# A change to a kernel

A Trainium2 kernel in raw Bass. Each change is traced through the code before it is run; then its result is given, and at the end why.

## The inputs

The reference program's inputs, by name, type and shape:

~~~text
L0_attn_input_states: float32 [2, 512, 512]
L0_attn_in_proj_w: float32 [18560, 512]
L0_attn_conv_w: float32 [10240, 1, 4]
L0_attn_conv_b: float32 [10240]
L0_attn_dt_bias: float32 [128]
L0_attn_A_log: float32 [128]
L0_attn_D: float32 [128]
L0_attn_norm_w: float32 [8192]
L0_attn_out_w: float32 [512, 8192]
L0_ffn_w1: float32 [1376, 512]
L0_ffn_w3: float32 [1376, 512]
L0_ffn_w2: float32 [512, 1376]
L0_ffn_lora_A1: float32 [16, 512]
L0_ffn_lora_B1: float32 [1376, 16]
L0_ffn_lora_A3: float32 [16, 512]
L0_ffn_lora_B3: float32 [1376, 16]
L0_ffn_lora_A2: float32 [16, 1376]
L0_ffn_lora_B2: float32 [512, 16]
~~~

## The kernel

This version passes the check below. Parts that the changes do not touch are left out, as marked.

~~~python
from contextlib import ExitStack
import concourse.bass as bass
from concourse import mybir
F32 = mybir.dt.float32
F32R = mybir.dt.float32r
ALU = mybir.AluOpType
ACT = mybir.ActivationFunctionType
P = 128
BATCH, SEQ, HID = 2, 512, 512
TOK = BATCH * SEQ
KT = HID // P
HEADS, HDIM, GROUPS = 128, 64, 8
GH = HEADS // GROUPS
GCH = GH * HDIM
CT = GCH // P
INTER = HEADS * HDIM
CHUNKS = TOK // P
SC = SEQ // P
# ... lines 19 to 30 left out
SQ = 32
QUADS = P // SQ
# ... lines 33 to 36 left out
TILE_ORDER = [t for s in SLOT_TILES for t in s]
TILES = len(TILE_ORDER)
# ... lines 39 to 52 left out
KINDS = 3
# ... lines 54 to 57 left out
STACK = 3 * 2 * RANK
# ... lines 59 to 79 left out
ACT_CDEC = (8, 15)
def some(n):
    return not isinstance(n, int) or n > 0
def up_part(i):
    return i // UP_TILES, i % UP_TILES // 2, i % 2
def rows_of(m):
    return P if m < FT - 1 else FLAST
def build(nc, x_in, wp_in, ow_in, wdt_in, par_in, dt_bias_in, a_log_in,
          w1_in, w3_in, w2_in, la_in, lb_in, l2_in, out):
# ... lines 89 to 95 stand in the diff
            return ctx.enter_context(nc.sbuf_tensor(name, shape, dt))
        def sem(name):
            return ctx.enter_context(nc.semaphore(name))
        x_h, x_l = sb("x_h", [P, KT, TOK], F32R), sb("x_l", [P, KT, TOK], F32R)
        acc = sb("acc", [P, CHUNKS, HID])
        ident, ones = sb("ident", [P, P]), sb("ones", [P, 1])
        ident_r = sb("ident_r", [P, P], F32R)
        minus_half, eps = sb("minus_half", [P, 1]), sb("eps", [P, 1])
        cdecT = sb("cdecT", [P, CHUNKS])
# ... lines 105 to 113 left out
        def under(name, shape):
            with nc.sbuf_tensor(name, shape, F32) as t:
                return t
        sgT = under("sgT", [P, BATCH, CT, SEQ])
        sgT_r = sc("sgT_r", [P, BATCH, CT, SEQ], F32R)
        x_ch = under("x_ch", [P, BATCH, CT, SEQ])
        x_chr = sc("x_chr", [P, BATCH, CT, SEQ], F32R)
        ow_h = sc("ow_h", [P, CT, HID], F32R)
        ow_raw = under("ow_raw", [P, CT, HID])
        ow_l = sc("ow_l", [P, CT, HID], F32R)
        w_h = sc("w_h", [P, WRING, PIECE], F32R)
        w_raw = under("w_raw", [P, WRING, PIECE])
        w_l = sc("w_l", [P, WRING, PIECE], F32R)
        bcT = under("bcT", [P, BATCH, 2, SEQ])
        bcTr = sc("bcTr", [P, BATCH, 2, SEQ], F32R)
        decay = sc("decay", [P, GH, P])
# ... lines 130 to 135 stand in the diff
        xw_l = sc("xw_l", [P, GCH], F32R)
        state = sc("state", [P, GCH])
        y = under("y", [P, CT, P])
# ... lines 139 to 144 stand in the diff
        cdec = sc("cdec", [P, BATCH, GH, SC])
        par = sc("par", [P, BATCH, NPAR])
        scan_ctx.close()
        ffn_ctx = ctx
        def fb(name, shape, dt=F32):
            return ffn_ctx.enter_context(nc.sbuf_tensor(name, shape, dt))
        hidden_0a, hidden_1a = fb("hidden_0a", [P, CT, SEQ]), fb("hidden_1a", [P, CT, SEQ])
        hidden_0b = fb("hidden_0b", [P, FT - CT, SEQ])
        lbT = fb("lbT", [P, FFN], F32R)
# ... lines 154 to 162 left out
        w2_raw = under("w2_raw", [P, W2RING, 512])
# ... lines 164 to 198 left out
        colsT = [t[:, h * 512:(h + 1) * 512] for t in (xw, state) for h in range(2)]
# ... lines 200 to 206 left out
        MIDDLE = (GROUPS - 1) * CHUNKS + SC - 1
        def total_of(K):
            return xt[1][:, 0:1] if K == MIDDLE else cbb[:, 2 * P:2 * P + 1]
# ... lines 210 to 244 left out
        x_l_ready = sem("x_l_ready")
# ... lines 246 to 253 left out
        wl_ready = sem("wl_ready")
        owh_ready = sem("owh_ready")
        owl_ready = sem("owl_ready")
        pj_done = sem("pj_done")
        tap0_ready = sem("tap0_ready")
        tap_step = sem("tap_step")
        conv_ready = sem("conv_ready")
        silu_done = sem("silu_done")
        gate_done = sem("gate_done")
# ... lines 263 to 269 stand in the diff
        st_done = sem("st_done")
        out_done = sem("out_done")
        ss_done = sem("ss_done")
        decay_seen = sem("decay_seen")
        mask_ready = sem("mask_ready")
        exp_ready = sem("exp_ready")
        s_ready = sem("s_ready")
        xdt_ready = sem("xdt_ready")
        xw_ready = sem("xw_ready")
# ... lines 279 to 325 left out
        def tile_no(u, i):
            return u * TILES + i
# ... lines 328 to 342 left out
        def ahead(g, b, i, lead):
            gu, bu = following(g, b)
            if i + lead < TILES:
                return gu, bu, i + lead
            gu, bu = following(gu, bu)
            return gu, bu, i + lead - TILES
        def ahead_is(last, b, i, lead):
            return not last or (b == 0 and i + lead < TILES)
        def slot(last, k):
            b, c = k // SC, k % SC
            return [] if last and b == 1 else [FIRST_TILE[c] + n for n in range(len(SLOT_TILES[c]))]
        def up_no(i):
            return UP_FIRST + i
        def hidden_no(b, m):
            return b * FT + m
        def next_chunk(last, g, k):
            if k + 1 < CHUNKS:
# ... lines 360 to 376 stand in the diff
                sp.dma_start(w_raw[:, i % WRING, :], wp_in[gu, TILE_ORDER.index(tile_at(2 * gu + bu, i))]).then_inc(w_loaded[i % WRING], 16)
            def load_next_w(g, last, b, i):
                if ahead_is(last, b, i, WRING):
                    gu, bu = following(g, b)
                    sp.wait_ge(pj_done, tile_no(2 * gu + bu, i) + 1)
                    load_w(*ahead(g, b, i, WRING))
            def load_ow(g, js):
                if some(g):
                    sp.wait_ge(out_done, g * 2 * CHUNKS - 1 + js[0] // OW_EARLY)
# ... lines 386 to 393 left out
            def load_decay(g, k, q):
                src = rows_dram[k].rearrange("(n h) t -> n (h t)", h=QH)[g * QUARTERS + q]
                sp.dma_start(decay[:, quarter(q), :].rearrange("p h t -> p (h t)"),
                             src.unsqueeze(0).broadcast_to([P, QH * P])).then_inc(decay_loaded[q], 16)
            def load_ec(g, k):
                for a in range(2):
                    src = ecum_dram[k, a].rearrange("(g n) t -> g (n t)", g=GROUPS)[g]
                    sp.dma_start(ec[a * HDIM:(a + 1) * HDIM, :, :].rearrange("p n t -> p (n t)"),
                                 src.unsqueeze(0).broadcast_to([HDIM, CT * P])).then_inc(ec_loaded, 16)
# ... lines 403 to 419 stand in the diff
                             ncumT[:, seq(b)].rearrange("p (c t) -> p c t", c=SC)).then_inc(rows_stored, 16)
            def store_ecum(b):
                for a in range(2):
                    dst = ecum_dram.rearrange("c a m t -> a m c t")[a, :, b * SC:(b + 1) * SC, :]
                    src = ecumT[a:P:2, seq(b)].rearrange("p (c t) -> p c t", c=SC)
                    sp.dma_start(dst, src).then_inc(ecum_stored, 16)
            x_t = x_in.rearrange("(c p) n -> c p n", p=P)
            for c in range(CHUNKS):
                sp.dma_start(acc[:, c, :], x_t[c]).then_inc(x_loaded[c], 16)
# ... lines 429 to 439 left out
            def refill(i):
                sp.wait_ge(pj_done, i + 1)
                load_w(0, (i + WRING) // TILES, (i + WRING) % TILES)
            def store_cols(b, ks):
                for k in ks:
                    n = b * KINDS + k
                    sp.wait_ge(cols_out, n + 1)
                    dst = cols_dram.rearrange("g b p (k n) -> b k p g n", k=KINDS)[b, k]
                    sp.dma_start(dst, colsT[n % 4].rearrange("p (g n) -> p g n", g=GROUPS)).then_inc(cols_stored[n % 4], 16)
# ... lines 449 to 486 left out
            for i in range(15, TILES - 1):
# ... lines 488 to 509 left out
            def last_chunk(k):
                K = LAST * CHUNKS + k
                if k < CHUNKS - 1:
                    fetch_x(LAST, k + 1)
# ... lines 514 to 516 left out
                    if k == SC:
                        sp.wait_ge(x_stored[1], stored_no(K + 1))
                    sp.wait_ge(z_scaled, n_across(LAST, k + 1))
                    load_ec(LAST, k + 1)
                    if k == SC + 1:
                        store_x(LAST, k + 2)
# ... lines 523 to 535 left out
            def body(g, last):
                for k in range(CHUNKS):
# ... lines 538 to 544 left out
                    if c == 0:
                        gu, bu = following(g, b)
                        if some(K):
# ... lines 548 to 550 left out
                    if c < SC - 1:
                        fetch_x(gn, kn)
                    if k == 0:
                        if some(g):
                            load_next_w(g - 1, False, 1, TILES - 1)
                            load_ow(g, range(OW_EARLY, OW_EARLY + 2))
                        else:
                            refill(TILES - 1)
# ... lines 559 to 564 left out
                    if c == 0 and some(K):
                        sp.wait_ge(x_stored[1], stored_no(K + 1))
                    if more and kn % SC > 0:
                        if some(n_across(gn, kn)):
                            sp.wait_ge(z_scaled, n_across(gn, kn))
                        load_ec(gn, kn)
                    if c == 0 and k > 0:
                        load_next_w(g, last, b - 1, TILES - 1)
                    elif c > 0 and tiles:
                        load_next_w(g, last, b, tiles[0] - 1)
                    first = not some(K)
                    if not first:
                        load_next_w(g, last, b, tiles[0])
# ... lines 578 to 584 stand in the diff
                        load_next_w(g, last, b, i)
                    if c == SC - 1:
                        store_x(gn, kn + 1)
                    if k == CHUNKS - 1:
                        load_ow(g + 1, range(OW_EARLY))
                    if last and k == SC - 1:
                        first_up()
            body(0, False)
            for g in range(1, GROUPS - 1):
                body(g, False)
            body(GROUPS - 1, True)
            sp.wait_ge(out_done, 2 * KEND)
# ... lines 597 to 608 left out
        def _(pool):
# ... lines 610 to 633 left out
            def weigh_x(g, k):
                b, c = k // SC, k % SC
                if c == SC - 1:
                    return
                K = g * CHUNKS + k
                pool.wait_ge(xdt_ready, K + 1)
                if not (isinstance(g, int) and K == 0):
                    pool.wait_ge(st_done, n_state(g, k))
                else:
# ... lines 643 to 651 stand in the diff
                b, c = k // SC, k % SC
                if c == SC - 1:
                    return
                pool.wait_ge(xw_h_ready, n_state(g, k) + 1)
                pool.tensor_tensor(xw_l[:, :], xw[:, :], xw_h[:, :].bitcast(F32), ALU.subtract).then_inc(xw_l_ready, 1)
# ... lines 657 to 663 stand in the diff
            def square_sum(g, k):
                K = g * CHUNKS + k
                pool.wait_ge(sq_ready, K + 1)
                pool.tensor_tensor(y[:, 0:4, :], y[:, 0:4, :], y[:, 4:8, :], ALU.add).then_inc(sum_step, 1)
                pool.wait_ge(sum_step, 2 * K + 1)
                pool.tensor_tensor(y[:, 0:2, :], y[:, 0:2, :], y[:, 2:4, :], ALU.add).then_inc(sum_step, 1)
                pool.wait_ge(sum_step, 2 * K + 2)
                pool.tensor_tensor(y[:, 0, :], y[:, 0, :], y[:, 1, :], ALU.add).then_inc(sum_ready, 1)
            def inverse_root(g, k):
# ... lines 673 to 680 left out
            for n in range(LEAD + TILES):
                if n == LEAD + TILES - 1:
                    weigh_x(0, 0)
                w_low(0, n // TILES, n % TILES)
# ... lines 685 to 737 left out
            def body(g, last):
                for k in range(CHUNKS):
# ... lines 740 to 766 left out
                    if some(g * CHUNKS + k):
# ... lines 768 to 801 left out
        def _(act):
# ... lines 803 to 806 left out
            def w_high(gu, bu, i):
                s, u = i % WRING, 2 * gu + bu
                act.wait_ge(w_loaded[s], (u * (TILES // WRING) + i // WRING + 1) * 16)
# ... lines 810 to 853 left out
                act.wait_ge(mask_ready, (g * CHUNKS + k) * QUARTERS + q + 1)
                for h in range(q * QH, (q + 1) * QH):
                    last = act.activation(decay[:, h, :], decay[:, h, :], ACT.Exp, bias=cols[:, b, CUM, c, h:h + 1], scale=-1.0)
                last.then_inc(exp_ready, 1)
            def copy_b(g, k):
                K = g * CHUNKS + k
                act.wait_ge(mt_done, K + 1)
                act.activation(b_tok_h[:, :], cbb[:, P:2 * P], ACT.Copy).then_inc(b_tok_ready, 1)
            def xw_high(g, k):
# ... lines 863 to 868 stand in the diff
                act.wait_ge(g_ready, K + 1)
                if some(K):
                    act.wait_ge(out_done, 2 * K)
                act.activation(gT_h[:, :, :], sgT[:, b, :, tok(c)], ACT.Copy).then_inc(gTh_ready, 1)
            def square(g, k):
                K, b, c = g * CHUNKS + k, k // SC, k % SC
                act.wait_ge(g_ready, K + 1)
                if some(K):
                    act.wait_ge(ss_done, K)
                act.activation(y[:, :, :], sgT[:, b, :, tok(c)], ACT.Square, scale=GCH ** -0.5).then_inc(sq_ready, 1)
# ... lines 879 to 913 left out
            for i in range(TILES - 1):
# ... lines 915 to 920 left out
                if i < TILES - 2:
                    w_high(0, (i + LEAD) // TILES, (i + LEAD) % TILES)
# ... lines 923 to 953 left out
            drain(0, 0, TILES - 1)
# ... lines 955 to 990 left out
            def last_chunk(k):
                pairs = LAST_PAIRS[k]
                if k == SC:
# ... lines 994 to 999 left out
                    gate(LAST, 1, TILES - 1)
# ... lines 1001 to 1047 left out
            def body(g, last):
                for k in range(CHUNKS):
# ... lines 1050 to 1092 left out
                    first = not some(g * CHUNKS + k)
                    if first:
# ... lines 1095 to 1100 left out
                    if first:
                        tile(tiles[2:3])
                    copy_b(gn, kn)
                    if k == 0:
                        if not first:
                            ow_high(g, OW_EARLY)
                        ow_high(g, OW_EARLY + 1)
                    if not first:
                        tile(tiles[1:2])
                    exps(gn, kn, 0)
                    if k == 0:
                        if not first:
# ... lines 1113 to 1121 left out
                    if not first:
                        tile(tiles[3:-1])
                    exps(gn, kn, 3)
                    if first:
# ... lines 1126 to 1137 left out
            act.wait_ge(out_done, 2 * KEND)
# ... lines 1139 to 1156 left out
        def _(dve):
# ... lines 1158 to 1176 left out
            def norm_low(k, c):
                dve.wait_ge(x_h_ready, k * CHUNKS + c + 1)
                dve.tensor_tensor(x_l[:, :, tok(c)], norm_bank(k, c)[:, :].rearrange("p (k t) -> p k t", k=KT),
                                  x_h[:, :, tok(c)].bitcast(F32), ALU.subtract).then_inc(x_l_ready, 1)
# ... lines 1181 to 1251 left out
                    dve.scalar_tensor_tensor(out=conv(bu, t)[:, s:], in0=bank_of(u, i)[:, 0:SEQ - s], scalar=w,
                                             in1=conv(bu, t)[:, s:], op0=ALU.mult, op1=ALU.add
                                             ).then_inc(conv_ready if s == TAPS - 1 else tap_step, 1)
            def ow_low(g, j):
                dve.wait_ge(owh_ready, g * CT + j + 1)
                dve.scalar_tensor_tensor(out=ow_l[:, j, :], in0=ow_raw[:, j, :], scalar=par[:, 0, NORM0 + j:NORM0 + j + 1],
                                         in1=ow_h[:, j, :].bitcast(F32), op0=ALU.mult, op1=ALU.subtract).then_inc(owl_ready, 1)
            def scale_x(g, k):
                K, b, c = g * CHUNKS + k, k // SC, k % SC
# ... lines 1261 to 1267 stand in the diff
                    dve.wait_ge(in_done, K * QUARTERS)
                    if (k - 1) % SC < SC - 1:
                        dve.wait_ge(xw_ready, n_state(*((g, k) if k else (g - 1, CHUNKS))))
                if on_pe(K):
                    for h in range(2):
                        last = dve.tensor_tensor(per_head(xdt[:, half(h)]), per_head(xt[h][:, :]),
# ... lines 1274 to 1280 stand in the diff
                    by = dts[:, a, :].unsqueeze(2).unsqueeze(3).broadcast_to([P, CT, QUADS // 2, SQ])
                    last = dve.tensor_tensor(xd[:, a, :, :, :], xs[:, a, :, :, :], by, ALU.mult)
                last.then_inc(xdt_ready, 1)
# ... lines 1284 to 1289 stand in the diff
                    dve.wait_ge(st_done, n_state(g, k - 2))
                if c == SC - 1:
                    dve.wait_ge(st_done, n_state(g, k - 1))
                dve.transpose(x_sq_of(k).rearrange("p b n t -> p n b t"), x_ch[:, b, :, tok(c)]).then_inc(x_turned, 1)
            def scores(g, k, q):
                K = g * CHUNKS + k
                if q == 0:
                    dve.wait_ge(b_tok_ready, K + 1)
                    dve.tensor_tensor(b_tok_l[:, :], cbb[:, P:2 * P], b_tok_h[:, :].bitcast(F32), ALU.subtract).then_inc(b_low_ready, 1)
                dve.wait_ge(exp_ready, K * QUARTERS + q + 1)
                d = decay[:, quarter(q), :]
                dve.tensor_tensor(d, d, cbb[:, 0:P].unsqueeze(1).broadcast_to([P, QH, P]), ALU.mult).then_inc(s_ready, 1)
# ... lines 1302 to 1320 left out
            def gated(g, k):
                K, b, c = g * CHUNKS + k, k // SC, k % SC
                if c == 0:
                    dve.wait_ge(gate_done, gate_no(2 * g + b, CT))
                    if K == 0:
                        dve.wait_ge(early_gates, EARLY_GATES // 2)
                dve.wait_ge(y_ready, K + 1)
                for h in range(2):
                    s = sgT[:, b, h * 4:h * 4 + 4, tok(c)]
                    dve.tensor_tensor(s, yb[h][:, :].rearrange("p (n t) -> p n t", n=4), s, ALU.mult
                                      ).then_inc(g_ready if h else g_half, 1)
# ... lines 1332 to 1339 left out
            def add_state(g, k):
                c = k % SC
                if c == SC - 1:
                    return
                dve.wait_ge(st_done, n_state(g, k) + 1)
                if c > 0:
                    dve.wait_ge(state_faded, n_fade(g, k) + 1)
                if isinstance(g, int) and g == 0 and k == 0:
                    dve.wait_ge(cols_stored[2], 16)
                    dve.wait_ge(cols_stored[3], 16)
                for h in range(2):
                    if c > 0:
                        last = dve.tensor_tensor(state[:, half(h)], state[:, half(h)], xt[h][:, :], ALU.add)
                    else:
                        last = dve.tensor_copy(state[:, half(h)], xt[h][:, :])
                last.then_inc(state_ready, 1)
            def mean_square(g, k):
                K = g * CHUNKS + k
                dve.wait_ge(ss_done, K + 1)
                dve.tensor_scalar(mean_sq[:, :], total_of(K), EPS, None, ALU.add).then_inc(mean_ready, 1)
            def accumulate(g, k):
                K = g * CHUNKS + k
                dve.wait_ge(out_done, 2 * K + 2)
                dve.wait_ge(rstd_ready, K + 1)
                dve.scalar_tensor_tensor(out=acc[:, k, :], in0=ob[:, :], scalar=rstd[:, 0:1], in1=acc[:, k, :],
                                         op0=ALU.mult, op1=ALU.add).then_inc(acc_ready, 1)
            def copy_cols(b):
                for k in range(KINDS):
# ... lines 1368 to 1372 left out
                    dst = colsT[m % 4].rearrange("p (g c h) -> p g c h", g=GROUPS, c=SC)
                    dve.tensor_copy(dst, src).then_inc(cols_out, 1)
            for i in range(TILES):
# ... lines 1376 to 1390 left out
            for q in range(QUARTERS):
                scores(0, 0, q)
# ... lines 1393 to 1420 left out
                dve.tensor_tensor(w2_full[m], w2_full[m], (cbb, ob)[m % 2][0:r, :], ALU.add).then_inc(merged, 1)
            def hid_low(m):
                r = rows_of(m)
                dve.wait_ge(hid_h_ready, m + 1)
                for b in range(BATCH):
                    last = dve.tensor_tensor(hid_l[0:r, m % FHID, seq(b)], hidden[b][m][0:r, :],
                                             hid_h[0:r, m % FHID, seq(b)].bitcast(F32), ALU.subtract)
                last.then_inc(hid_l_ready, 1)
            def last_chunk(k):
# ... lines 1430 to 1438 stand in the diff
                    lb_low()
                    low_low(0)
                    for q in range(QUARTERS):
                        scores(LAST, k + 1, q)
                    gate_up(pairs[0])
                    return
                gate_up(pairs[0] - 1)
                fade(LAST, k)
                add_skip(LAST, k)
                add_state(LAST, k)
                mean_square(LAST, k - 1)
                gated(LAST, k)
                if k == SC + 1:
                    turn_x(LAST, k + 2)
                if k < CHUNKS - 1:
                    scale_x(LAST, k + 1)
                accumulate(LAST, k - 1)
# ... lines 1456 to 1460 left out
                if k < CHUNKS - 1:
                    for q in range(QUARTERS):
                        scores(LAST, k + 1, q)
                    gate_up(pairs[1])
                    norm_low(1, k - 1)
                else:
# ... lines 1467 to 1469 left out
                    mean_square(LAST, k)
                    accumulate(LAST, k)
# ... lines 1472 to 1475 left out
            def body(g, last):
                for k in range(CHUNKS):
# ... lines 1478 to 1486 left out
                        last_chunk(k)
                        continue
                    late = last and c == SC - 1
                    before = (g, k - 1) if k else (g - 1, CHUNKS - 1)
                    first = not some(g * CHUNKS + k)
                    if late:
                        norm_apply(1, 0)
                        norm_apply(1, 1)
# ... lines 1495 to 1504 stand in the diff
                        gated(g, k)
                    if c == 1:
                        turn_x(g, k + 2)
                    if c == SC - 1:
                        turn_x(gn, kn + 2)
                    if late:
                        norm_low(1, 0)
                        norm_low(1, 1)
                        accumulate(*before)
                        turn_x(gn, kn + 1)
# ... lines 1515 to 1517 left out
                        for q in range(QUARTERS):
                            scores(gn, kn, q)
                        mean_square(g, k)
                        norm_low(1, 2)
                        accumulate(g, k)
                        norm_moments(1, c)
                        continue
                    taps_of(tiles[:1])
# ... lines 1526 to 1536 stand in the diff
                        if first:
                            fade(gn, kn)
                    if last and c == SC - 2:
                        norm_moments(1, 0)
                        norm_moments(1, 1)
                    taps_of(tiles[1:2])
                    if k == 0 and not first:
# ... lines 1544 to 1550 stand in the diff
                    if k == 0:
                        scale_across(gn, kn)
                        for j in range(OW_EARLY + 2, CT):
                            ow_low(g, j)
                        scores(gn, kn, 0)
                        scores(gn, kn, 1)
                    scores(gn, kn, 2)
                    if k == 0:
                        scores(gn, kn, 3)
                    taps_of(tiles[3:-1])
                    if k > 0:
                        scores(gn, kn, 3)
# ... lines 1563 to 1579 left out
        def _(pe):
            def split_product(dst, terms, more=False, opens=True):
                for k, (wh, wl, xh, xl) in enumerate(terms):
                    pe.matmul(dst, wh, xh, start=(opens and k == 0), stop=False)
                    pe.matmul(dst, wh, xl, start=False, stop=False)
                    last = pe.matmul(dst, wl, xh, start=False, stop=(k == len(terms) - 1 and not more))
                return last
            def norm_transpose(k, c):
                pe.wait_ge(xn_ready, k * CHUNKS + c + 1)
# ... lines 1589 to 1595 stand in the diff
                    pe.wait_ge(gate_done, gate_no(2 * GROUPS - 1, CT) - 1)
                if k == 1 and c > SC:
                    pe.wait_ge(x_l_ready, CHUNKS + c)
                for q in range(KT):
                    last = pe.transpose(norm_bank(k, c)[:, tok(q)].bitcast(F32R), normed(k, c, y_r, sgT_r)[:, q, :], ident_r[:, :])
                last.then_inc(xnT_psum, 1)
            def project(gu, bu, i):
                u = 2 * gu + bu
                first = isinstance(u, int) and u == 0
                s = i % WRING
                pe.wait_ge(wl_ready, tile_no(u, i) + 1)
                if first and FIRST_WIDE <= i < FIRST_WIDE + 2:
                    pe.wait_ge(x_l_ready, i + 3)
                else:
                    back = 4 if first and i >= 2 * FIRST_WIDE or isinstance(u, int) and u == 1 and i < 2 else 2
                    if first and FIRST_WIDE + 2 <= i < 2 * FIRST_WIDE:
                        back = 4
                    tu, ti = (u, i - back) if i >= back else (u - 1, TILES + i - back)
                    if some(ti + 1) and (not first or i >= back):
                        kind, t = tile_at(tu, ti)
                        if kind == "c":
                            pe.wait_ge(conv_ready, conv_no(tu, t) + 1)
                        else:
                            pe.wait_ge(gate_done, gate_no(tu, t) + 1)
                split_product(bank_of(u, i)[:, :], [(w_h[:, s, tok(q)], w_l[:, s, tok(q)], x_h[:, q, seq(bu)], x_l[:, q, seq(bu)])
                                                for q in range(KT)]).then_inc(pj_done, 1)
            def turn_x(g, k):
# ... lines 1623 to 1630 stand in the diff
                for n in range(CT):
                    last = pe.transpose(xt_r[n // 4][:, tok(n % 4)], x_chr[:, b, n, tok(c)], ident_r[:, :])
                last.then_inc(tx_done, 1)
            def match(g, k):
                K, b, c = g * CHUNKS + k, k // SC, k % SC
                if some(K):
                    pe.wait_ge(s_ready, K * QUARTERS)
                if some(K - 1):
                    pe.wait_ge(mean_ready, K - 1)
                pe.transpose(cbb[:, P:2 * P].bitcast(F32R), bcTr[:, b, 0, tok(c)], ident_r[:, :])
                pe.matmul(cbb[:, 0:P], bcT[:, b, 0, tok(c)], bcT[:, b, 1, tok(c)], start=True, stop=True).then_inc(mt_done, 1)
            def inside(g, k):
                K, c = g * CHUNKS + k, k % SC
                pe.wait_ge(xdt_ready, K + 1)
                if c > 0:
                    pe.wait_ge(z_scaled, n_across(g, k) + 1)
                elif some(K):
# ... lines 1648 to 1672 left out
            def new_state(g, k):
# ... lines 1674 to 1678 left out
                if some(n_state(g, k)):
                    pe.wait_ge(state_ready, n_state(g, k))
                if on_pe(K):
                    pe.wait_ge(xdt_ready, K + 1)
                if g == GROUPS - 1 and k in (SC, CHUNKS - 2):
                    pe.wait_ge(x_l_ready, CHUNKS + k - 1)
                if K == MIDDLE + 1:
# ... lines 1686 to 1689 left out
            def out_half(g, k, part):
# ... lines 1691 to 1701 left out
                if part == 0:
                    pe.wait_ge(gTh_ready, K + 1)
                    if some(K):
# ... lines 1705 to 1709 left out
                if k == 0:
                    low_rows()
                    pe.wait_ge(owl_ready, g * CT + OW_EARLY * (part + 1))
                    last = low_weights()
                else:
                    low_weights()
                    last = low_rows()
                last.then_inc(out_done, 1)
            def square_total(g, k):
# ... lines 1719 to 1725 stand in the diff
            def step_product(b):
                dst = dt_bank[b][:, :]
                pe.wait_ge(x_h_ready, SC * (b + 1))
                for q in range(KT):
                    pe.matmul(dst, wdt_h[:, tok(q)], x_h[:, q, seq(b)], start=(q == 0), stop=False)
                pe.wait_ge(wdt_l_ready, 1)
                for q in range(KT):
                    pe.matmul(dst, wdt_l[:, tok(q)], x_h[:, q, seq(b)], start=False, stop=False)
                pe.wait_ge(x_l_ready, SC * (b + 1))
                for q in range(KT):
                    last = pe.matmul(dst, wdt_h[:, tok(q)], x_l[:, q, seq(b)], start=False, stop=(q == KT - 1))
# ... lines 1737 to 1755 left out
            for i in range(TILES):
                project(0, 0, i)
# ... lines 1758 to 1766 left out
            project(0, 1, 0)
            pe.wait_ge(cols_out, KINDS * BATCH)
            turn_x(0, 0)
            LAST = GROUPS - 1
            KEND = GROUPS * CHUNKS
            def low_product(b):
                dst, rank = low_bank[b][0:STACK, :], [slice(q * STACK, (q + 1) * STACK) for q in range(KT)]
                pe.wait_ge(x_h_ready, CHUNKS + SC * (b + 1))
                for q in range(KT):
                    pe.matmul(dst, la_h[:, rank[q]], x_h[:, q, seq(b)], start=(q == 0), stop=False)
                    pe.matmul(dst, la_l[:, rank[q]], x_h[:, q, seq(b)], start=False, stop=False)
                pe.wait_ge(x_l_ready, CHUNKS + SC * (b + 1))
                for q in range(KT):
                    last = pe.matmul(dst, la_h[:, rank[q]], x_l[:, q, seq(b)], start=False, stop=(q == KT - 1))
# ... lines 1781 to 1798 left out
                b, m, w = up_part(i)
                pe.wait_ge(low_l_ready, 2 * b + 2)
                pe.matmul(pj[w][0:rows_of(m), :], lb[m], low[b][w], start=False, stop=True).then_inc(pj_done, 1)
            def second_lora(m):
                if m >= 2:
                    pe.wait_ge(merged, m - 1)
                pe.matmul((cbb, ob)[m % 2][0:rows_of(m), :], a2[m], b2, start=True, stop=True).then_inc(lora_psum, 1)
            def last_chunk(k):
                t = 2 * LAST_PAIRS[k][0]
# ... lines 1808 to 1816 stand in the diff
                    pe.wait_ge(la_l_ready, 1)
                    pe.wait_ge(gate_done, gate_no(2 * GROUPS - 1, CT))
                    low_product(0)
                    out_half(LAST, k, 0)
                    up(t, False)
                    pe.wait_ge(lb_l_ready, 1)
                    up_lora(t)
                    up(t + 1)
                    out_half(LAST, k, 1)
                    up(t + 2)
                    up(t + 3)
                elif k < CHUNKS - 1:
# ... lines 1829 to 1851 left out
            def body(g, last):
                for k in range(CHUNKS):
# ... lines 1854 to 1857 left out
                    def projects(ii):
                        for i in ii:
                            project(gu, bu, i)
                    if last and b == 1:
                        last_chunk(k)
                        continue
                    first = not some(g * CHUNKS + k)
                    if first:
                        projects(tiles[1:2])
                    inside(g, k)
                    if first:
# ... lines 1869 to 1878 stand in the diff
                        projects(tiles[:1])
# ... lines 1880 to 1886 stand in the diff
                        match(gn, kn)
                    if c == SC - 1:
                        if not last:
                            projects(tiles[1:])
                        out_half(g, k, 0)
                        if last:
                            norm_transpose(1, 2)
                            square_total(g, k)
                        out_half(g, k, 1)
# ... lines 1896 to 1902 stand in the diff
                    if k == 0:
                        projects(tiles[-1:])
                        out_half(g, k, 1)
                    else:
                        out_half(g, k, 1)
                        projects(tiles[-1:])
            body(0, False)
            for g in range(1, GROUPS - 1):
                body(g, False)
# ... lines 1912 to 1948 left out
def kernel(**inputs):
# ... lines 1950 to 1964 left out
    wp = np.stack([(wx if kind == "c" else wg)[:, t] for kind, t in TILE_ORDER], axis=1)
# ... lines 1966 to 2005 left out
    args = [nc.dram_tensor(k, v.shape, mybir.dt.from_np(v.dtype), kind="ExternalInput").ap() for k, v in arrays.items()]
    args.append(nc.dram_tensor("out", (TOK, HID), F32, kind="ExternalOutput").ap())
# ... lines 2008 to 2010 left out
~~~

## The check

Each version is built for the chip and then run in the instruction-level simulator with its race detector on. The run must end, and the outputs must be finite and agree with the reference within bounds. A version can fail by a data race, a semaphore race, a deadlock, NaN or inf, wrong values, a read of memory that it has not written, or a refusal by the build. The simulator fills memory that was never written with NaN and refuses most reads of bytes that still belong to an earlier tile. The race detector takes semaphore waits and drains, with what follows from them, as order. Queue order serves between TensorE's matmuls and transposes, except in the row-tile case below; on another engine it does not order a compute instruction's write after an earlier compute instruction's read, whatever the distance. It also counts as data races, when nothing orders them, two engines on one PSUM bank and 32-partition quadrant, reads included; two matmuls from different row tiles of one tiling mode into one bank and quadrant; and two Pool instructions in which different Q7 cores both read or both write the same 16 partitions, the cores being counted from each operand's start partition. A wait on an engine's compute instruction covers its earlier compute instructions. Most reads of SBUF or PSUM bytes last written under another tensor's name are refused, padding included.

## Change 1, to the kernel above

~~~diff
--- before.py
+++ after.py
@@ -89,7 +89,7 @@
     rows_dram = nc.dram_tensor("cum_scratch", (CHUNKS, HEADS, P), F32, kind="Internal").ap()
     ecum_dram = nc.dram_tensor("ecum_scratch", (CHUNKS, 2, HEADS // 2, P), F32, kind="Internal").ap()
     cols_dram = nc.dram_tensor("cols_scratch", (GROUPS, BATCH, P, UNIT_COLS), F32, kind="Internal").ap()
-    xt_dram = nc.dram_tensor("xt_scratch", (2, P, GCH), F32, kind="Internal").ap()
+    xt_dram = nc.dram_tensor("xt_scratch", (SC, P, GCH), F32, kind="Internal").ap()
     cdec_dram = nc.dram_tensor("cdec_scratch", (BATCH, GROUPS, GH * SC), F32, kind="Internal").ap()
     with ExitStack() as ctx:
         def sb(name, shape, dt=F32):
@@ -130,6 +130,7 @@
         ec_sq = under("ec_sq", [P, QUADS, CT, SQ])
         ec = sc("ec", [P, CT, P])
         xdt = sc("xdt", [P, GCH])
+        xh_sq = under("xh_sq", [P, QUADS, CT, SQ])
         xw_h = sc("xw_h", [P, GCH], F32R)
         xw = under("xw", [P, GCH])
         xw_sq = under("xw_sq", [P, QUADS, CT, SQ])
@@ -139,6 +140,7 @@
         y_r = sc("y_r", [P, CT, P], F32R)
         gT_h = sc("gT_h", [P, CT, P], F32R)
         x_rows = under("x_rows", [P, GCH])
+        gT_sq = under("gT_sq", [P, QUADS, CT, SQ])
         gT_l = sc("gT_l", [P, CT, P], F32R)
         b_tok_h, b_tok_l = sc("b_tok_h", [P, P], F32R), sc("b_tok_l", [P, P], F32R)
         cols = sc("cols", [P, BATCH, KINDS, SC, GH])
@@ -263,7 +265,7 @@
         early_gates = sem("early_gates")
         tx_done = sem("tx_done")
         x_turned = sem("x_turned")
-        x_stored = [sem(f"x_stored{n}") for n in range(2)]
+        x_stored = [sem(f"x_stored{n}") for n in range(SC)]
         x_fetched = sem("x_fetched")
         mt_done = sem("mt_done")
         in_done = sem("in_done")
@@ -360,17 +362,17 @@
                 return True, g, k + 1
             return not last, g + 1, 0
         def x_sq_of(k):
-            return ec_sq if k % SC == 1 else xw_sq
+            return (gT_sq, ec_sq, xh_sq, xw_sq)[k % SC]
+        def rows_at(k):
+            return xw if k % SC == 0 else x_rows
         def on_pe(K):
-            return K % SC == 0 or K < SC - 1
-        def pe_no(K):
-            return K + 1 if K < SC - 1 else SC - 1 + K // SC
+            return K < SC - 1
         def moved_no(K):
-            return 1 if K < SC else (SC - 1) * (K // SC - 1) + K % SC + 1
+            return K - SC + 2
         def turned_no(K):
             return moved_no(K) + (0, 1, -1, 0)[K % SC]
         def stored_no(K):
-            return 16 * QUADS * (K // 2 if K % 2 else K // SC)
+            return 16 * QUADS * (K + 1) // SC if K % SC == SC - 1 else 16 * QUADS * (K // SC)
         @block.sync
         def _(sp):
             def load_w(gu, bu, i):
@@ -403,17 +405,18 @@
             def store_x(g, k):
                 K = g * CHUNKS + k
                 sp.wait_ge(x_turned, turned_no(K))
-                dst = xt_dram[K % 2].rearrange("(b t) (c f) -> c t b f", b=QUADS, c=QUADS)
+                dst = xt_dram[K % SC].rearrange("(b t) (c f) -> c t b f", b=QUADS, c=QUADS)
                 for q in range(QUADS):
                     sp.dma_start(dst[q], x_sq_of(k)[q * SQ:(q + 1) * SQ, :, :, :].rearrange("p b n t -> p b (n t)")
-                                 ).then_inc(x_stored[K % 2], 16)
+                                 ).then_inc(x_stored[K % SC], 16)
             def fetch_x(g, k):
                 K = g * CHUNKS + k
                 if on_pe(K):
                     return
-                sp.wait_ge(x_stored[K % 2], stored_no(K))
-                sp.wait_ge(out_done, 2 * (K - 1))
-                sp.dma_start(x_rows[:, :], xt_dram[K % 2]).then_inc(x_fetched, 16)
+                sp.wait_ge(x_stored[K % SC], stored_no(K))
+                if k % SC > 0:
+                    sp.wait_ge(out_done, 2 * (K - 1))
+                sp.dma_start(rows_at(k)[:, :], xt_dram[K % SC]).then_inc(x_fetched, 16)
             def store_rows(b):
                 cs = slice(b * SC, (b + 1) * SC)
                 sp.dma_start(rows_dram[cs].rearrange("c h t -> h c t"),
@@ -578,7 +581,9 @@
                     if c == 1:
                         store_x(g, k + 2)
                     if c == SC - 1:
+                        store_x(gn, kn)
                         store_x(gn, kn + 2)
+                        fetch_x(gn, kn)
                     if k == 0 and not first:
                         load_ow(g, range(OW_EARLY + 2, CT))
                     for i in tiles[2 if first else 1:-1]:
@@ -643,9 +648,7 @@
                     pool.wait_ge(cols_stored[0], 32)
                     pool.wait_ge(cols_stored[1], 32)
                 if c == 2:
-                    pool.wait_ge(x_stored[1], stored_no(K + 1))
-                elif c == 0 and some(K):
-                    pool.wait_ge(x_stored[0], stored_no(K + 2))
+                    pool.wait_ge(x_stored[SC - 1], stored_no(K + 1))
                 pool.tensor_tensor(per_head(xw[:, :]), per_head(xdt[:, :]), spread(cols[:, b, ELAST, c, :], HDIM),
                                    ALU.mult).then_inc(xw_ready, 1)
             def xw_low(g, k):
@@ -657,7 +660,9 @@
             def gT_low(g, k):
                 K, b, c = g * CHUNKS + k, k // SC, k % SC
                 pool.wait_ge(gTh_ready, K + 1)
-                if not on_pe(K + 1):
+                if c == SC - 1 and K < GROUPS * CHUNKS - 1:
+                    pool.wait_ge(x_stored[0], stored_no(K + 1))
+                elif K < GROUPS * CHUNKS - 1 and not on_pe(K + 1):
                     pool.wait_ge(xdt_ready, K + 2)
                 pool.tensor_tensor(gT_l[:, :, :], sgT[:, b, :, tok(c)], gT_h[:, :, :].bitcast(F32),
                                    ALU.subtract).then_inc(gTl_ready, 1)
@@ -863,6 +868,9 @@
                 if k % SC == SC - 1:
                     return
                 act.wait_ge(xw_ready, n_state(g, k) + 1)
+                K = g * CHUNKS + k
+                if k % SC == 0 and some(K):
+                    act.wait_ge(x_stored[2], stored_no(K + 2))
                 act.activation(xw_h[:, :], xw[:, :], ACT.Copy).then_inc(xw_h_ready, 1)
             def gT_high(g, k):
                 K, b, c = g * CHUNKS + k, k // SC, k % SC
@@ -1261,7 +1269,7 @@
                 if c == 0:
                     dve.wait_ge(unit_loaded[b], g * 32 + 32)
                 if on_pe(K):
-                    dve.wait_ge(tx_done, pe_no(K))
+                    dve.wait_ge(tx_done, K + 1)
                 else:
                     dve.wait_ge(x_fetched, 16 * moved_no(K))
                 if not (isinstance(g, int) and K == 0):
@@ -1274,7 +1282,7 @@
                                                  spread(cols[:, b, DT, c, h * 8:h * 8 + 8], HDIM), ALU.mult)
                     last.then_inc(xdt_ready, 1)
                     return
-                xs = x_rows.rearrange("p (a s n t) -> p a n s t", a=2, s=QUADS // 2, n=CT)
+                xs = rows_at(k).rearrange("p (a s n t) -> p a n s t", a=2, s=QUADS // 2, n=CT)
                 xd = xdt.rearrange("p (n a s t) -> p a n s t", n=CT, a=2, s=QUADS // 2)
                 dts = cols[:, b, DT, c, :].rearrange("p (n a) -> p a n", a=2)
                 for a in range(2):
@@ -1284,6 +1292,8 @@
             def turn_x(g, k):
                 K, b, c = g * CHUNKS + k, k // SC, k % SC
                 dve.wait_ge(silu_done, conv_no(2 * g + b, CONV_TILES))
+                if c == 0:
+                    dve.wait_ge(out_done, 2 * (K - 1))
                 if c == 1:
                     dve.wait_ge(z_scaled, n_across(g, k))
                 if c == 2:
@@ -1430,9 +1440,9 @@
                 pairs = LAST_PAIRS[k]
                 if k == SC:
                     add_skip(LAST, k)
-                    add_state(LAST, k)
                     norm_apply(1, k - 1)
                     gated(LAST, k)
+                    add_state(LAST, k)
                     norm_low(1, k - 1)
                     scale_x(LAST, k + 1)
                     scale_across(LAST, k + 1)
@@ -1495,10 +1505,16 @@
                     if k != 1:
                         fade(g, k)
                     add_skip(g, k)
+                    if c == SC - 1:
+                        turn_x(gn, kn)
                     if first:
                         gated(g, k)
                         add_state(g, k)
                         taps_of(tiles[2:3])
+                    elif c == 0:
+                        mean_square(*before)
+                        gated(g, k)
+                        add_state(g, k)
                     else:
                         add_state(g, k)
                         mean_square(*before)
@@ -1526,11 +1542,13 @@
                     if k == 0 and not first:
                         for j in range(OW_EARLY // 2):
                             ow_low(g, j)
+                    if c == SC - 1:
+                        accumulate(*before)
+                        turn_x(gn, kn + 1)
+                        scores(gn, kn, 0)
                     scale_x(gn, kn)
-                    if not first:
+                    if not first and c < SC - 1:
                         accumulate(*before)
-                    if c == SC - 1:
-                        turn_x(gn, kn + 1)
                     if k == 0:
                         for j in range(OW_EARLY + 1 if first else OW_EARLY // 2, OW_EARLY + 2):
                             ow_low(g, j)
@@ -1544,7 +1562,8 @@
                         fade(gn, kn)
                     if k > 0:
                         scale_across(gn, kn)
-                        scores(gn, kn, 0)
+                        if c < SC - 1:
+                            scores(gn, kn, 0)
                         scores(gn, kn, 1)
                     if not first:
                         taps_of(tiles[2:3])
@@ -1589,7 +1608,7 @@
                 if k == 0 and c >= 4:
                     pe.wait_ge(x_l_ready, c - 3)
                 if k == 1 and c == 2:
-                    pe.wait_ge(xdt_ready, (GROUPS - 1) * CHUNKS + SC + 1)
+                    pe.wait_ge(x_l_ready, CHUNKS + 1)
                 if k == 1 and c in (SC, SC + 1):
                     pe.wait_ge(state_ready, n_state(GROUPS - 1, c + 2))
                 if k == 1 and c == SC - 1:
@@ -1623,8 +1642,6 @@
                 K, b, c = g * CHUNKS + k, k // SC, k % SC
                 if c == 0:
                     pe.wait_ge(silu_done, conv_no(2 * g + b, CONV_TILES))
-                if K == MIDDLE + 1:
-                    pe.wait_ge(x_l_ready, CHUNKS + 2)
                 if some(K):
                     pe.wait_ge(xdt_ready, K)
                     pe.wait_ge(state_ready, n_state(g, k))
@@ -1719,7 +1736,7 @@
                 K = g * CHUNKS + k
                 pe.wait_ge(sum_ready, K + 1)
                 if K == MIDDLE:
-                    pe.wait_ge(xdt_ready, K + 2)
+                    pe.wait_ge(x_l_ready, CHUNKS + 2)
                 pe.matmul(total_of(K), y[:, 0, :], ones[:, :], start=True, stop=True).then_inc(ss_done, 1)
             pe.wait_ge(const_ready, 1)
             pe.wait_ge(turn_ready, 1)
@@ -1808,9 +1825,10 @@
                 inside(LAST, k)
                 if k > SC:
                     square_total(LAST, k - 1)
+                if k == SC:
+                    project(LAST, 1, TILES - 1)
                 new_state(LAST, k)
                 if k == SC:
-                    project(LAST, 1, TILES - 1)
                     match(LAST, k + 1)
                     norm_transpose(1, k - 1)
                     across(LAST, k + 1)
@@ -1869,10 +1887,15 @@
                         projects(tiles[2:3])
                     if not first:
                         square_total(*((g, k - 1) if k else (g - 1, CHUNKS - 1)))
+                    late_state = c == 0 and not first
+                    if late_state:
+                        projects(tiles[:1])
                     new_state(g, k)
                     if first:
                         projects(tiles[3:4])
-                    if not first:
+                    if late_state:
+                        projects(tiles[1:2])
+                    elif not first:
                         if last and c == SC - 1:
                             norm_transpose(1, 0)
                             norm_transpose(1, 1)
@@ -1880,7 +1903,6 @@
                     if last and c == SC - 1:
                         match(gn, kn)
                         projects(tiles[1:-1])
-                        turn_x(gn, kn)
                     else:
                         if on_pe(gn * CHUNKS + kn):
                             turn_x(gn, kn)
@@ -1896,7 +1918,7 @@
                         continue
                     across(gn, kn)
                     if not first:
-                        projects(tiles[1:3])
+                        projects(tiles[2 if c == 0 else 1:3])
                     out_half(g, k, 0)
                     if not first:
                         projects(tiles[3:-1])
~~~

### Trace

**Step 1. Hunks in order.**
- `xt_dram` grows from 2 to SC=4 slots.
- `xh_sq` lies under `xw_h`. `gT_sq` lies under `gT_l`, as `x_rows` does.
- `x_stored` becomes four semaphores.
- `x_sq_of` gives gT_sq, ec_sq, xh_sq, xw_sq for c=0..3. `rows_at` gives xw for c=0, else x_rows. `on_pe` becomes K<3. `moved_no` is K-2. `turned_no` and `stored_no` follow.
- SP: `store_x` and `fetch_x` are reindexed, and c=0 fetches without the out_done wait. Iterations with c=3 gain `store_x(gn, kn)` and `fetch_x(gn, kn)`.
- Pool: `weigh_x` waits x_stored[3] at c=2 only. `gT_low` waits x_stored[0] at c=3.
- ACT: `xw_high` waits x_stored[2] at c=0.
- DVE: `scale_x` reads `rows_at(k)`. `turn_x` gains a c=0 wait. Accumulate, turn_x, scores, gated and add_state are reordered.
- PE: three x_l_ready edits, project moved before new_state, DVE-side turn for every K>=3, and a late new_state at c=0.

**Step 2. Counting turns.** Chunk 1 turns K=3. Chunk 3 turns 4, then 6, then 5. Chunk 5 turns 7. Chunk 7 turns 8, 10, 9. `turned_no` gives 3→1, 4→2+0=2, 5→3+1=4, 6→4-1=3, 7→5. At the end, chunk 59 turns 60, 62, 61 and last_chunk 5 turns 63. SP stores in that same order, so the counts match.

**Step 3. Store counts.** Each chunk adds 4·16=64. K=3: 64·4//4=64, the first on index 3. K=4, 5 and 6: 64 each. K=7: 128. K=60: 64·15, with stores 4, 8, ..., 60 making 15. K=63: 64·16, also right.

**Step 4. New names and space.** `gT_sq` and `xh_sq` hold 4·8·32·4 = 4096 bytes per partition, equal to `gT_l` and `xw_h` (8·128·4 and 1024·4). No sum grows. The bytes are written by `dve.transpose` under the name from `x_sq_of` before `store_x` reads them, since `sp.wait_ge(x_turned, ...)` stands between. `xw` is written by the fetch under its own name, and `scale_x` reads it as `xw` after x_fetched. DVE reads and writes only SBUF fp32 there, which is legal.

**Step 5. Is gT_sq safe against x_rows and gT_l?** For K=8, `turn_x` waits out_done 14, so chunk 6's matmuls have read gT_l. gT_low(6) had waited xdt_ready 8, so scale_x(7) has read x_rows. gT_low(7) then waits x_stored[0] ≥ stored_no(8)=128 before overwriting gT_sq. All three users are separated.

**Step 6. Is xw free when fetch(8) writes it?** Its last readers belong to chunk 6 (c=2). DVE's add_state(6) waits st_done for that state, and turn_x(8) comes later on DVE. The chain x_turned, store and x_stored[0] leads to the fetch. weigh_x(8) overwrites xw only after `pool.wait_ge(xdt_ready, K + 1)`. Closed by those two waits.

**Step 7. xh_sq and xw_sq.** turn_x(10) waits st_done for all states before chunk 8, so the xw_h of chunk 6 has been read. `act.wait_ge(x_stored[2], stored_no(K + 2))` holds xw_high(8) until store 10 has landed. xw_sq of chunk 7 is guarded in weigh_x(6) by x_stored[3] ≥ 128.

**Step 8. DRAM slots.** Store(K+4) reuses the slot of fetch(K). turn_x(K+4) follows scale_x(K) on DVE, which waited x_fetched. Ordered.

**Step 9. Does x_fetched ever have two fetches open?** All fetches share this one semaphore, and scale_x(K) waits 16·(K-2). The Trainium skill's DMA page says that two DMAs in flight on one semaphore can satisfy the earlier one's wait with the later one's engine completions. So fetch(K+1) must be issued only after scale_x(K)'s wait has passed.
- Fetch(10), c=2: out_done 18 covers out(8). gT_low(8) waited xdt_ready 10, hence scale_x(9). Ordered. Fetch(11) is alike.
- Fetch(8), c=0: it follows turn_x(8), which is after scale_x(7) on DVE. Ordered.
- Fetch(9), c=1: it waits x_stored[1] ≥ stored_no(9) and out_done 16, which is out(7). gT_low(7) has c=3 and now takes only the x_stored[0] branch, with no xdt_ready 9.

**Step 10. Other paths to scale_x(8).** In DVE iteration 7 the new order is `accumulate(*before)`, `turn_x(gn, kn + 1)`, `scores(gn, kn, 0)`, `scale_x(gn, kn)`. The turn of 9 therefore precedes scale_x(8), and x_stored[1] proves nothing about it. accumulate(6), which used to follow scale_x, now precedes it, so its acc_ready gives no such order either. On PE, out_half(7, 1) ends iteration 7, and inside(8), the first printed wait on xdt_ready 9, comes afterwards. match(8) asks only s_ready 32, the scores of chunks 0 to 7. On SP, `fetch_x(gn, kn)` stands in iteration 8 before that iteration's printed load_next_w calls.

Before the change c=0 went through PE, so fetch 9 followed fetch 7, and this pair did not exist.

**Step 11. Hidden lines.** SP lines 548 to 550 (c=0, before the fetch) and the body orders of Pool and ACT are left out. A wait on xdt_ready there would close the gap, but none is printed. The first instance is fetch(4) against fetch(5): scale_x(4) waits 32, while fetch(5) waits out_done 8 and x_stored[1] 64. The increments of fetch(5) have no printed order after that wait.

**Step 12. Deadlock around the new order.** scores(8,0) needs exp_ready and b_tok, from match(8), which PE issues in iteration 7 after s_ready 32 and mean_ready 7. No cycle.

**Step 13. PE and the last group.** At c=0 the projects run as [:1], new_state, [1:2], [2:3], each tile once. DVE matches with gated before add_state. square_total(59) waits x_l_ready 10, and norm_low(1,1) precedes mean_square(59) on DVE. In last_chunk(4), project moves before new_state and DVE's add_state after gated. y_ready comes from add_skip, so there is no circular wait. Some bank choices are left out.

**Step 14. Weighing.** Data buffers are guarded. What stays open is the shared x_fetched: fetch(c=1) has no printed order after scale_x's wait for fetch(c=0), first at K=4 and 5, because the c=3 gT_low has no link to xdt_ready and accumulate moved ahead of scale_x. An order-based detector should report a wait that different increments can meet. A hidden wait could still save it, so the forecast is a semaphore race with real doubt.

Verdict before the run: it fails with a semaphore race (chance of passing: 41 in 100).

### Result

The version passed the check. It also gave the right result on a Trainium2 chip.

## Why change 1 passed

A near version failed with a data race:

~~~text
RaceCondition: Single-core race (core 0)
WRITE(xt_scratch) without proper synchronization with prior op WRITE(xt_scratch) that updates x_stored0 to 16, but this WRITE only waited on x_stored0 >= 0. Both are SDMA packets (numbered per (queue, engine) ring, over the whole run, in the order their producers registered them): prior is packets on HWDGE queue of SP (qSPDynamicHW) engines 0,1,2,3,4,5,6,7,8,9,10,11,12,13,14,15 (#110 on engine 0); current is packets on HWDGE queue of SP (qSPDynamicHW) engines 0,1,2,3,4,5,6,7,8,9,10,11,12,13,14,15 (#114 on engine 0): same ring (engine 0), but no packet from #110 up to (not including) #114 carri [cut]
[cut]
~~~

From that version to this one (the hunks that bear on the fault; 5 others are left out):

~~~diff
--- before.py
+++ after.py
@@ -90,5 +90,5 @@
     ecum_dram = nc.dram_tensor("ecum_scratch", (CHUNKS, 2, HEADS // 2, P), F32, kind="Internal").ap()
     cols_dram = nc.dram_tensor("cols_scratch", (GROUPS, BATCH, P, UNIT_COLS), F32, kind="Internal").ap()
-    xt_dram = nc.dram_tensor("xt_scratch", (2, P, GCH), F32, kind="Internal").ap()
+    xt_dram = nc.dram_tensor("xt_scratch", (SC, P, GCH), F32, kind="Internal").ap()
     cdec_dram = nc.dram_tensor("cdec_scratch", (BATCH, GROUPS, GH * SC), F32, kind="Internal").ap()
     with ExitStack() as ctx:
@@ -266,5 +266,5 @@
         tx_done = sem("tx_done")
         x_turned = sem("x_turned")
-        x_stored = [sem(f"x_stored{n}") for n in range(2)]
+        x_stored = [sem(f"x_stored{n}") for n in range(SC)]
         x_fetched = sem("x_fetched")
         mt_done = sem("mt_done")
@@ -373,5 +373,5 @@
             return moved_no(K) + (0, 1, -1, 0)[K % SC]
         def stored_no(K):
-            return 16 * QUADS * (K // 2 if K % 2 else K // 2 - 1)
+            return 16 * QUADS * (K + 1) // SC if K % SC == SC - 1 else 16 * QUADS * (K // SC)
         @block.sync
         def _(sp):
@@ -406,16 +406,16 @@
                 K = g * CHUNKS + k
                 sp.wait_ge(x_turned, turned_no(K))
-                dst = xt_dram[K % 2].rearrange("(b t) (c f) -> c t b f", b=QUADS, c=QUADS)
+                dst = xt_dram[K % SC].rearrange("(b t) (c f) -> c t b f", b=QUADS, c=QUADS)
                 for q in range(QUADS):
                     sp.dma_start(dst[q], x_sq_of(k)[q * SQ:(q + 1) * SQ, :, :, :].rearrange("p b n t -> p b (n t)")
-                                 ).then_inc(x_stored[K % 2], 16)
+                                 ).then_inc(x_stored[K % SC], 16)
             def fetch_x(g, k):
                 K = g * CHUNKS + k
                 if on_pe(K):
                     return
-                sp.wait_ge(x_stored[K % 2], stored_no(K))
+                sp.wait_ge(x_stored[K % SC], stored_no(K))
                 if k % SC > 0:
                     sp.wait_ge(out_done, 2 * (K - 1))
-                sp.dma_start(rows_at(k)[:, :], xt_dram[K % 2]).then_inc(x_fetched, 16)
+                sp.dma_start(rows_at(k)[:, :], xt_dram[K % SC]).then_inc(x_fetched, 16)
             def store_rows(b):
                 cs = slice(b * SC, (b + 1) * SC)
~~~

The easiest break is in `xt_dram`. At c=3, SP runs `store_x(gn, kn)` and `store_x(gn, kn + 2)` back to back, for example chunks 4 and 6, before `fetch_x(gn, kn)`. Here `xt_dram[K % SC]` puts them in slots 0 and 2.

The near version used `xt_dram[K % 2]` and one `x_stored[K % 2]`, so both went to slot 0. Its message names two writes of `xt_scratch`: the prior one raises `x_stored0` to 16, the later one had waited only for 0. Ring numbers #110 and #114 lie four apart, which fits four DMAs per store; the pair is likely chunk 4's first DMA and chunk 6's first. The deciding rule, a skill page's and the message's, is that one DMA's write is not ordered after an earlier DMA's write on the same queue; a wait for the full semaphore count orders them.

Reuse of a slot comes four chunks later. Chunk 8's store follows SP's own `sp.wait_ge(x_stored[K % SC], stored_no(K))` for chunk 4, at 64. Chunk 4's fetch is covered too: `dve.wait_ge(x_fetched, 16 * moved_no(K))` precedes the turn of chunk 8 on DVE, and the store waits for that turn.

In the kernel before the change chunk 4 was never stored, because `on_pe` held for c=0, so two slots served.

The trace in hindsight. The forecast of step 14 went wrong. The waits listed in step 9 are in the code, but its rule is stricter than needed: the increments of the next fetch are also safe when they are ordered after those that the wait counted. Step 11 rightly left room for a hidden wait. Step 10 found no link from `scale_x(8)` to `out_done` 16, but did not follow the projects that PE runs ahead of `out_half(7, 0)`. In c=3 iterations PE runs `projects(tiles[1:])` ahead of `out_half(g, k, 0)`, and those projects and halves wait for work of Pool and ACT. If Pool runs `weigh_x(8)`, which waits for `xdt_ready` 9, ahead of work that they need, `out_done` 16 comes after the `x_fetched` wait. The body orders of Pool and ACT are not printed, so the link stays open. The taps on DVE are hardly the link: the early `turn_x(gn, kn)` of that iteration already waits in `silu_done` for the conv tiles of the next unit. Step 10 also says that `match(8)` asks only `s_ready` 32; the printed code waits for `mean_ready` 7 too, which `mean_square(6)` gives before `scale_x(8)`.

Step 14 then ranked this open path as the first fault. The passing version shows no such semaphore race.

Step 8 argued reuse after four chunks correctly, but never visited the tighter pair, stores 4 and 6, both issued before fetch(4). The arithmetic of steps 2, 3 and 9 recounts correctly.

To carry over. When a change adds DMA stores through a DRAM ring, list the stores issued before each fetch and check that no two share a slot without a full-count wait between them. Before calling a shared DMA semaphore racy, follow the waits of everything issued earlier on the engine whose completion gates the next DMA.
